# A change to a kernel

A Trainium2 kernel in raw Bass. Each change is traced through the code before it is run; then its result is given, and at the end why.

## The kernel

This version passes the check below.

~~~python
from contextlib import ExitStack
import concourse.bass as bass
from concourse import mybir
LOOKED_UP = 9
def choose_tables(rows):
    small = sorted(sorted(range(len(rows)), key=lambda t: (rows[t], t))[:LOOKED_UP])
    return [t for t in range(len(rows)) if t not in small], small
def pack_groups(places):
    wanted = {7: 24, 5: 18}
    groups, start = [], 0
    for k in range(places // 3):
        height = min(wanted.get(k, 3 * k + 2), places - 1)
        groups.append((start, height, [j for j in range(3 * k, 3 * k + 3) if j > 0]))
        start += height
    return groups
def pair_order(places, features):
    def row(i, j):
        a, b = sorted((features[i], features[j]))
        return a * places - a * (a + 1) // 2 + b - a - 1
    order = []
    for _, _, cols in pack_groups(places):
        for i in range(cols[-1]):
            order += [row(i, j) for j in cols if j > i]
    return order
def dlrm_tower(nc, bottom, ids, id_rows, tables, small_tables, w1, w1_bottom, b1, w2, b2, w3, y_out):
    f32, f32r, i32 = mybir.dt.float32, mybir.dt.float32r, mybir.dt.int32
    ACT = mybir.ActivationFunctionType
    ALU = mybir.AluOpType
    BATCH, D = bottom.shape
    P = 128
    TILE = P
    HALVES = 2
    UNIT = TILE * HALVES
    UNITS = BATCH // UNIT
    SLOTS = 2 * HALVES
    H1, H2 = w1.shape[1], w2.shape[1]
    N1, N2 = H1 // P, H2 // P
    GATHERED, K = len(tables), len(small_tables)
    E = GATHERED + 1
    PLACES = E + K
    FB = 3
    TURNS = -(-E // FB)
    EVAC = HALVES * TURNS + K
    J = PLACES - 1
    ROWS = small_tables[0].shape[0]
    RCH = 8
    RP = ROWS // RCH
    assert RP * RCH == ROWS and RP <= P and all(t.shape[0] == ROWS for t in small_tables)
    HOT = 4
    PIECES = K * RCH // HOT
    RING = 2
    assert RCH == 2 * HOT and PIECES % RING == 0
    Q = 4
    QP = P // Q
    XB = 16
    BANKS = UNIT // Q // XB
    QX = UNIT // Q
    GROUPS = pack_groups(PLACES)
    PACK = 3
    CHUNKS = PACK + 1
    assert sum(h for _, h, _ in GROUPS) == P
    TURNED = 3
    assert EVAC % TURNED == 0
    ctx = ExitStack()
    with ctx:
        def sb(name, shape, dt):
            return ctx.enter_context(nc.sbuf_tensor(name, shape, dt))
        def pb(name, shape):
            return ctx.enter_context(nc.psum_tensor(name, shape, f32))
        def sem(name):
            return ctx.enter_context(nc.semaphore(name))
        emb = [sb(f"emb{s}", [P, E, D], f32) for s in range(SLOTS)]
        idx = [sb(f"idx{s}", [P, GATHERED], i32) for s in range(SLOTS)]
        xt = sb("xt", [P, UNIT, PLACES], f32)
        tab_hi = sb("tab_hi", [RP, K, RCH * D], f32r)
        tab_lo = sb("tab_lo", [RP, K, RCH * D], f32r)
        id_bc = sb("id_bc", [P, K, UNIT], i32)
        hot = sb("hot", [RP, RING, HOT, UNIT], f32r)
        row_i = sb("row_i", [P, RCH], i32)
        gram_sb = sb("gram_sb", [P, J, QX], f32)
        pairs = sb("pairs", [P, Q, PACK, QX], f32)
        pairs_hi = sb("pairs_hi", [P, PACK, UNIT], f32r)
        pairs_lo = sb("pairs_lo", [P, PACK, UNIT], f32r)
        bot_hi = sb("bot_hi", [P, UNIT], f32r)
        bot_lo = sb("bot_lo", [P, UNIT], f32r)
        w1_hi = sb("w1_hi", [P, CHUNKS, H1], f32r)
        w1_lo = sb("w1_lo", [P, CHUNKS, H1], f32r)
        w2_hi = sb("w2_hi", [P, N1, H2], f32r)
        w2_lo = sb("w2_lo", [P, N1, H2], f32r)
        w3_sb = sb("w3_sb", [P, N2], f32)
        b1_sb = sb("b1_sb", [P, N1], f32)
        b2_sb = sb("b2_sb", [P, N2], f32)
        h1_f = sb("h1_f", [P, 2, UNIT], f32)
        h1_hi = sb("h1_hi", [P, N1, UNIT], f32r)
        h1_lo = sb("h1_lo", [P, N1, UNIT], f32r)
        h2_sb = sb("h2_sb", [P, N2, UNIT], f32)
        y_sb = h2_sb[0:1, 0, :]
        ident = sb("ident", [P, P], f32)
        def stage(tensor, at, width):
            flat = tensor[:, :, :].rearrange("p a b -> p (a b)")
            assert (at + width) * 4 <= tensor[:, :, :].free_nbytes()
            return flat[:, at:at + width]
        w1_stage = stage(emb[3], 0, PACK * H1)
        bottom_stage = stage(emb[3], PACK * H1, H1)
        w2_stage = stage(emb[2], 0, N1 * H2)
        spots = ([stage(emb[1], 0, RCH * D), stage(emb[1], RCH * D, RCH * D), stage(emb[2], N1 * H2, RCH * D)]
                 + [stage(xt, n * RCH * D, RCH * D) for n in range(K - 3)])
        tab_stage = [spot[0:RP, :] for spot in spots]
        turned = pb("turned", [P, TURNED, 512])
        grams = pb("grams", [P, 2, 512])
        layer = pb("layer", [P, 2, 512])
        row_of = pb("row_of", [P, 512])
        gathered = [[sem(f"gathered{s}_{g}") for g in range(TURNS)] for s in range(SLOTS)]
        idx_in = [sem(f"idx_in{s}") for s in range(SLOTS)]
        bottom_in = [sem(f"bottom_in{s}") for s in range(SLOTS)]
        stage_zero = sem("stage_zero")
        tab_in = [sem(f"tab_in{t}") for t in range(K)]
        w1_in = sem("w1_in")
        w2_in = sem("w2_in")
        small_in = sem("small_in")
        tab_hi_done = sem("tab_hi_done")
        tab_split = sem("tab_split")
        w_hi_done = sem("w_hi_done")
        w_split = sem("w_split")
        pad_zero = sem("pad_zero")
        ident_zero = sem("ident_zero")
        ident_ready = sem("ident_ready")
        rows_made = sem("rows_made")
        rows_ready = sem("rows_ready")
        tile_begun = sem("tile_begun")
        ids_in = sem("ids_in")
        hot_ready = sem("hot_ready")
        hot_first_used = sem("hot_first_used")
        turned_ready = sem("turned_ready")
        looked_up = sem("looked_up")
        xt_ready = sem("xt_ready")
        bot_hi_ready = sem("bot_hi_ready")
        bot_lo_ready = sem("bot_lo_ready")
        gram_ready = sem("gram_ready")
        gram_out = [sem("gram_out_by_scalar"), sem("gram_out_by_vector")]
        packed = [sem(f"packed{half}") for half in range(2)]
        packed_by_pool = [sem(f"packed_by_pool{half}") for half in range(2)]
        pairs_hi_ready = sem("pairs_hi_ready")
        pairs_lo_ready = sem("pairs_lo_ready")
        layer1_done = sem("layer1_done")
        h1_hi_ready = sem("h1_hi_ready")
        h1_f_ready = sem("h1_f_ready")
        h1_lo_ready = sem("h1_lo_ready")
        layer2_done = sem("layer2_done")
        h2_ready = sem("h2_ready")
        layer3_done = sem("layer3_done")
        y_ready = sem("y_ready")
        y_stored = sem("y_stored")
        y_free = sem("y_free")
        block = ctx.enter_context(nc.Block())
        def places_of(g):
            return range(g * FB, min((g + 1) * FB, E))
        def first(u):
            return isinstance(u, int) and u == 0
        def last_unit(u):
            return isinstance(u, int) and u == UNITS - 1
        LOOKS = [("look", None, t) for t in range(K)]
        TURN0, TURN1 = ([("turn", h, g) for g in range(TURNS)] for h in range(HALVES))
        TURNS_WITH = [TURN0[n:n + 1] for n in range(TURNS)] + [TURN1[0:3], TURN1[3:5], TURN1[5:]]
        ITEMS = [item for look, turns in zip(LOOKS, TURNS_WITH) for item in [look, *turns]]
        assert len(TURNS_WITH) == K and len(ITEMS) == EVAC
        AHEAD = 5
        EARLY = [item for item in ITEMS if item not in TURN1]
        def over_units(engine, step, apart=1):
            pairs_of_units = (UNITS - 1 - apart) // 2
            step(0, 0)
            with engine.Fori(0, pairs_of_units) as v:
                step(v * 2 + 1, 1)
                step(v * 2 + 2, 0)
            for u in range(1 + 2 * pairs_of_units, UNITS):
                step(u, u % 2)
        def fills_of(u):
            if not last_unit(u):
                return [(range(Q), n * XB) for n in range(BANKS)]
            return [(tiles, n * XB) for tiles in (range(0, Q // 2), range(Q // 2, Q)) for n in range(BANKS)]
        def copy_gram(engine, copy, u, n):
            tiles, at = fills_of(u)[n]
            rows = slice(tiles[0] * QP, (tiles[-1] + 1) * QP)
            engine.wait_ge(gram_ready, u * BANKS + n + 1)
            copy(gram_sb[rows, :, at:at + XB],
                 grams[rows, n % 2, 0:XB * J].rearrange("p (x j) -> p j x", j=J)).then_inc(gram_out[n % 2], 1)
        PACKS = [[(group, q) for group in GROUPS for q in tiles] for tiles in ((0, 1), (2, 3))]
        POOL_PACKS = [[p for k, p in enumerate(packs) if k % 5 in (1, 3)] for packs in PACKS]
        def send_packs(engine, packs, done):
            for (start, height, cols), q in packs:
                engine.dma_start(
                    pairs[start:start + height, q, PACK - len(cols):PACK, :].rearrange("p c x -> p (c x)"),
                    gram_sb[q * QP:q * QP + height, cols[0] - 1:cols[-1], :].rearrange("p j x -> p (j x)"),
                ).then_inc(done, 16)
        def all_packed(engine, u):
            for half in range(2):
                by_pool = len(POOL_PACKS[half]) * 16 if last_unit(u) else 0
                engine.wait_ge(packed[half], (u + 1) * len(PACKS[half]) * 16 - by_pool)
                if by_pool:
                    engine.wait_ge(packed_by_pool[half], by_pool)
        @block.sync
        def _(sp):
            def load_tile(t, s):
                sp.dma_start(idx[s][:, :], ids[bass.ds(t * TILE, TILE), :]).then_inc(idx_in[s], 16)
                sp.dma_start(emb[s][:, 0, :], bottom[bass.ds(t * TILE, TILE), :]).then_inc(bottom_in[s], 16)
            sp.sem_inc(y_free, 1)
            load_tile(0, 0)
            sp.dma_start(id_bc[:, :, :], id_rows[:, 0:UNIT].partition_broadcast(P)).then_inc(ids_in, 16)
            for t in range(K):
                sp.dma_start(tab_stage[t], small_tables[t].rearrange("(p c) d -> p (c d)", c=RCH))\
                  .then_inc(tab_in[t], 16)
            sp.dma_start(w2_stage.rearrange("p (k n) -> p k n", k=N1),
                         w2.rearrange("(k p) n -> p k n", p=P)).then_inc(w2_in, 16)
            sp.dma_start(bottom_stage, w1_bottom).then_inc(w1_in, 16)
            sp.dma_start(b1_sb[:, :], b1).then_inc(small_in, 16)
            sp.dma_start(b2_sb[:, :], b2).then_inc(small_in, 16)
            sp.dma_start(w3_sb[:, :], w3).then_inc(small_in, 16)
            sp.wait_ge(tab_split, 2)
            load_tile(1, 1)
            sp.wait_ge(stage_zero, 1)
            at = 0
            for start, _, cols in GROUPS:
                c0 = PACK - len(cols)
                whole, width = cols[0], len(cols)
                sp.dma_start(w1_stage[start:start + whole, c0 * H1:PACK * H1],
                             w1[at:at + whole * width, :].rearrange("(i c) n -> i (c n)", c=width))\
                  .then_inc(w1_in, 16)
                at += whole * width
                for i in range(cols[0], cols[-1]):
                    n = cols[-1] - i
                    sp.dma_start(w1_stage[start + i:start + i + 1, (PACK - n) * H1:PACK * H1],
                                 w1[at:at + n, :].rearrange("(a c) n -> a (c n)", a=1)).then_inc(w1_in, 16)
                    at += n
            sp.wait_ge(tab_split, K)
            sp.wait_ge(w_split, 1)
            load_tile(2, 2)
            sp.wait_ge(w_split, 2)
            load_tile(3, 3)
            def step(u, par):
                more = not isinstance(u, int) or u + 2 < UNITS
                if more:
                    sp.wait_ge(turned_ready, u * HALVES * TURNS + TURNS)
                    load_tile((u + 2) * HALVES, par * HALVES)
                    sp.wait_ge(turned_ready, (u + 1) * HALVES * TURNS)
                    load_tile((u + 2) * HALVES + 1, par * HALVES + 1)
                if not first(u):
                    sp.wait_ge(pairs_lo_ready, u * PACK)
                for half in range(2):
                    if half == 0 or last_unit(u):
                        for by in gram_out:
                            sp.wait_ge(by, (u + 1 + half) * (BANKS // 2))
                    send_packs(sp, [p for p in PACKS[half] if not (last_unit(u) and p in POOL_PACKS[half])],
                               packed[half])
                if not first(u):
                    store(u - 1)
            def store(u):
                sp.wait_ge(y_ready, u + 1)
                sp.dma_start(y_out[bass.ds(u * UNIT, UNIT), :].rearrange("b c -> c b"), y_sb)\
                  .then_inc(y_stored, 16)
                sp.wait_ge(y_stored, (u + 1) * 16)
                sp.sem_inc(y_free, 1)
            over_units(sp, step, apart=3)
            store(UNITS - 1)
        @block.gpsimd
        def _(pool):
            pool.memset(ident[:, :], 0.0).then_inc(ident_zero, 1)
            pool.wait_ge(ident_zero, 1)
            pool.affine_select(out=ident[:, :], in_=ident[:, :], compare_op=ALU.not_equal, fill=1.0,
                               base=0, pattern=[[-1, P]], channel_multiplier=1).then_inc(ident_ready, 1)
            pool.iota(row_i[:, :], pattern=[[1, RCH]], base=0, channel_multiplier=RCH).then_inc(rows_made, 1)
            with pool.Fori(0, UNITS // 2) as v:
                for s in range(SLOTS):
                    pool.wait_ge(idx_in[s], (v + 1) * 16)
                    pool.sem_inc(tile_begun, 1)
                    for g in range(TURNS):
                        for e in places_of(g):
                            if e == 0:
                                continue
                            pool.indirect_dma_start(
                                emb[s][:, e, :], None, tables[e - 1],
                                bass.IndirectOffsetOnAxis(ap=idx[s][:, e - 1:e], axis=0),
                            ).then_inc(gathered[s][g], 16)
            pool.wait_ge(pairs_lo_ready, (UNITS - 1) * PACK)
            for half in range(2):
                for by in gram_out:
                    pool.wait_ge(by, (UNITS + half) * (BANKS // 2))
                send_packs(pool, POOL_PACKS[half], packed_by_pool[half])
        @block.scalar
        def _(act):
            for t in range(K):
                act.wait_ge(tab_in[t], 16)
                nc.scalar.activation(tab_hi[:, t, :], tab_stage[t], ACT.Copy).then_inc(tab_hi_done, 1)
            act.wait_ge(w2_in, 16)
            nc.scalar.activation(w2_hi[:, :, :].rearrange("p k n -> p (k n)"), w2_stage,
                                 ACT.Copy).then_inc(w_hi_done, 1)
            def w1_high():
                act.wait_ge(w1_in, (1 + sum(len(cols) for _, _, cols in GROUPS)) * 16)
                nc.scalar.activation(w1_hi[:, 0:PACK, :].rearrange("p c n -> p (c n)"), w1_stage,
                                     ACT.Copy).then_inc(w_hi_done, 1)
                nc.scalar.activation(w1_hi[:, PACK, :], bottom_stage, ACT.Copy).then_inc(w_hi_done, 1)
                act.wait_ge(small_in, 3 * 16)
            def to_xt(u, n, item):
                kind, h, k = item
                src = turned[:, n % TURNED, :]
                if kind == "turn":
                    act.wait_ge(turned_ready, (u * HALVES + h) * TURNS + k + 1)
                    e = places_of(k)
                    dst = xt[:, h * TILE:(h + 1) * TILE, e[0]:e[-1] + 1]
                    src = src[:, 0:len(e) * P].rearrange("p (e b) -> p b e", b=P)
                else:
                    act.wait_ge(looked_up, u * K + k + 1)
                    dst, src = xt[:, :, E + k], src[:, 0:UNIT]
                nc.scalar.activation(dst, src, ACT.Copy).then_inc(xt_ready, 1)
            def next_ids(u):
                act.wait_ge(hot_ready, (u + 1) * PIECES)
                act.dma_start(id_bc[:, :, :], id_rows[:, bass.ds((u + 1) * UNIT, UNIT)].partition_broadcast(P))\
                   .then_inc(ids_in, 16)
            def gram_copies(u, fills):
                for n in fills:
                    copy_gram(act, lambda out, x: nc.scalar.activation(out, x, ACT.Copy), u, n)
            def pairs_high(u):
                all_packed(act, u)
                for c in range(PACK):
                    nc.scalar.activation(pairs_hi[:, c, :].rearrange("p (q x) -> p q x", q=Q), pairs[:, :, c, :],
                                         ACT.Copy).then_inc(pairs_hi_ready, 1)
            def bottom_high(u):
                if not first(u):
                    act.wait_ge(layer1_done, u * N1)
                nc.scalar.activation(bot_hi[:, :], xt[:, :, 0], ACT.Copy).then_inc(bot_hi_ready, 1)
            def h1_high(u, parts):
                for n in parts:
                    if n >= 2:
                        act.wait_ge(h1_lo_ready, u * N1 + n - 1)
                    act.wait_ge(layer1_done, u * N1 + n + 1)
                    out = layer[:, n % 2, 0:UNIT]
                    nc.scalar.activation(h1_f[:, n % 2, :], out, ACT.Relu, bias=b1_sb[:, n:n + 1])\
                      .then_inc(h1_f_ready, 1)
                    nc.scalar.activation(h1_hi[:, n, :], out, ACT.Relu, bias=b1_sb[:, n:n + 1])\
                      .then_inc(h1_hi_ready, 1)
            def h2_out(u):
                act.wait_ge(y_free, u + 1)
                for m in range(N2):
                    act.wait_ge(layer2_done, u * N2 + m + 1)
                    nc.scalar.activation(h2_sb[:, m, :], layer[:, m % 2, 0:UNIT], ACT.Relu,
                                         bias=b2_sb[:, m:m + 1]).then_inc(h2_ready, 1)
            def y_row(u):
                act.wait_ge(layer3_done, u + 1)
                nc.scalar.activation(y_sb, layer[0:1, 0, 0:UNIT], ACT.Copy).then_inc(y_ready, 1)
            def next_item(u, n):
                if n == 0:
                    act.wait_ge(gram_ready, (u + 1) * BANKS)
                if n == 1:
                    act.wait_ge(bot_lo_ready, u + 1)
                to_xt(u + 1, n, ITEMS[n])
            def step(u, par):
                for n, item in enumerate(EARLY if last_unit(u) else ITEMS):
                    if n < AHEAD:
                        continue
                    if item == LOOKS[-1]:
                        if not last_unit(u):
                            next_ids(u)
                        if not (first(u) or last_unit(u)):
                            pairs_high(u - 1)
                    to_xt(u, n, item)
                if last_unit(u):
                    for n in range(0, 3):
                        to_xt(u, len(EARLY) + n, TURN1[n])
                    act.wait_ge(packed[0], u * len(PACKS[0]) * 16)
                    gram_copies(u, (0,))
                    pairs_high(u - 1)
                    gram_copies(u, (2,))
                    for n in range(3, TURNS):
                        to_xt(u, len(EARLY) + n, TURN1[n])
                    h1_high(u - 1, (0,))
                    gram_copies(u, (4, 6))
                    h1_high(u - 1, (1, 2, 3))
                    bottom_high(u)
                    h2_out(u - 1)
                    return
                if first(u):
                    w1_high()
                else:
                    h1_high(u - 1, (0,))
                gram_copies(u, (0, 2))
                if not first(u):
                    h1_high(u - 1, (1, 2))
                next_item(u, 0)
                if not first(u):
                    h1_high(u - 1, (3,))
                bottom_high(u)
                next_item(u, 1)
                next_item(u, 2)
                if not first(u):
                    h2_out(u - 1)
                next_item(u, 3)
                next_item(u, 4)
                if not first(u):
                    y_row(u - 1)
            act.wait_ge(tab_split, K)
            for n in range(AHEAD):
                to_xt(0, n, ITEMS[n])
            over_units(act, step)
            pairs_high(UNITS - 1)
            y_row(UNITS - 2)
            h1_high(UNITS - 1, range(N1))
            h2_out(UNITS - 1)
            y_row(UNITS - 1)
        @block.vector
        def _(dve):
            nc.vector.memset(w1_stage, 0.0).then_inc(stage_zero, 1)
            nc.vector.memset(pairs[:, :, :, :].rearrange("p q c x -> p (q c x)"), 0.0).then_inc(pad_zero, 1)
            nc.vector.memset(grams[:, 0, :], 0.0).then_inc(pad_zero, 1)
            nc.vector.memset(grams[:, 1, :], 0.0).then_inc(pad_zero, 1)
            dve.wait_ge(rows_made, 1)
            nc.vector.tensor_copy(row_of[:, 0:RCH], row_i[:, :]).then_inc(rows_ready, 1)
            dve.wait_ge(rows_ready, 1)
            def one_hot(u, n):
                t, c = n * HOT // RCH, n * HOT % RCH
                before, unit = (n - RING, u) if n >= RING else (n - RING + PIECES, u - 1)
                if n == 0:
                    dve.wait_ge(ids_in, (u + 1) * 16)
                if not first(u) or before == n - RING:
                    used = looked_up if before % 2 else hot_first_used
                    dve.wait_ge(used, unit * K + before // 2 + 1)
                nc.vector.tensor_tensor(
                    hot[:, n % RING, :, :],
                    id_bc[0:RP, t, :].unsqueeze(1).broadcast_to([RP, HOT, UNIT]),
                    row_of[0:RP, c:c + HOT].unsqueeze(2).broadcast_to([RP, HOT, UNIT]),
                    ALU.is_equal).then_inc(hot_ready, 1)
            for n in range(RING):
                one_hot(0, n)
            for t in range(K):
                dve.wait_ge(tab_hi_done, t + 1)
                nc.vector.tensor_tensor(tab_lo[:, t, :], tab_stage[t], tab_hi[:, t, :].bitcast(f32),
                                        ALU.subtract).then_inc(tab_split, 1)
                if t < 4:
                    one_hot(0, RING + t)
            dve.wait_ge(w_hi_done, 1)
            nc.vector.tensor_tensor(
                w2_lo[:, :, :].rearrange("p k n -> p (k n)"), w2_stage,
                w2_hi[:, :, :].rearrange("p k n -> p (k n)").bitcast(f32), ALU.subtract).then_inc(w_split, 1)
            for n in range(RING + 4, PIECES):
                one_hot(0, n)
            def w1_low():
                dve.wait_ge(w_hi_done, 3)
                nc.vector.tensor_tensor(
                    w1_lo[:, 0:PACK, :].rearrange("p c n -> p (c n)"), w1_stage,
                    w1_hi[:, 0:PACK, :].rearrange("p c n -> p (c n)").bitcast(f32), ALU.subtract)
                nc.vector.tensor_tensor(w1_lo[:, PACK, :], bottom_stage, w1_hi[:, PACK, :].bitcast(f32),
                                        ALU.subtract).then_inc(w_split, 1)
                dve.wait_ge(small_in, 3 * 16)
            def gram_copies(u, fills):
                for n in fills:
                    copy_gram(dve, nc.vector.tensor_copy, u, n)
            def pairs_low(u):
                all_packed(dve, u)
                for c in range(PACK):
                    dve.wait_ge(pairs_hi_ready, u * PACK + c + 1)
                    nc.vector.tensor_tensor(
                        pairs_lo[:, c, :].rearrange("p (q x) -> p q x", q=Q), pairs[:, :, c, :],
                        pairs_hi[:, c, :].rearrange("p (q x) -> p q x", q=Q).bitcast(f32),
                        ALU.subtract).then_inc(pairs_lo_ready, 1)
            def bottom_low(u):
                dve.wait_ge(bot_hi_ready, u + 1)
                nc.vector.tensor_tensor(bot_lo[:, :], xt[:, :, 0], bot_hi[:, :].bitcast(f32),
                                        ALU.subtract).then_inc(bot_lo_ready, 1)
            def h1_low(u, parts):
                for n in parts:
                    dve.wait_ge(h1_f_ready, u * N1 + n + 1)
                    dve.wait_ge(h1_hi_ready, u * N1 + n + 1)
                    nc.vector.tensor_tensor(h1_lo[:, n, :], h1_f[:, n % 2, :], h1_hi[:, n, :].bitcast(f32),
                                            ALU.subtract).then_inc(h1_lo_ready, 1)
            def one_hots(u, pieces):
                for n in pieces:
                    one_hot(u, n)
            def step(u, par):
                if first(u):
                    w1_low()
                else:
                    one_hots(u, range(6, PIECES))
                    if last_unit(u):
                        dve.wait_ge(packed[0], u * len(PACKS[0]) * 16)
                        gram_copies(u, (1,))
                    pairs_low(u - 1)
                if last_unit(u):
                    gram_copies(u, (3,))
                    h1_low(u - 1, (0,))
                    gram_copies(u, (5, 7))
                    h1_low(u - 1, (1, 2, 3))
                    bottom_low(u)
                    return
                if not first(u):
                    h1_low(u - 1, (0,))
                gram_copies(u, (1, 3))
                one_hots(u + 1, (0, 1))
                if not first(u):
                    h1_low(u - 1, (1, 2))
                one_hots(u + 1, (2, 3))
                if not first(u):
                    h1_low(u - 1, (3,))
                bottom_low(u)
                one_hots(u + 1, (4, 5))
            over_units(dve, step)
            pairs_low(UNITS - 1)
            h1_low(UNITS - 1, range(N1))
        @block.tensor
        def _(pe):
            pe.wait_ge(ident_ready, 1)
            pe.wait_ge(pad_zero, 3)
            def turn(u, par, n, h, g):
                s = par * HALVES + h
                if g == 0:
                    pe.wait_ge(bottom_in[s], (u - par) * 8 + 16)
                e = places_of(g)
                pe.wait_ge(gathered[s][g], ((u - par) * 8 + 16) * len([x for x in e if x]))
                for k, place in enumerate(e):
                    last = nc.tensor.transpose(turned[:, n % TURNED, k * P:(k + 1) * P],
                                               emb[s][:, place, :], ident[:, :])
                last.then_inc(turned_ready, 1)
            def look_up(u, n, t):
                out = turned[:, n % TURNED, 0:UNIT]
                if first(u):
                    pe.wait_ge(tab_split, t + 1)
                for c in range(RCH):
                    piece = (t * RCH + c) // HOT
                    if c % HOT == 0:
                        pe.wait_ge(hot_ready, u * PIECES + piece + 1)
                    for tab in (tab_hi, tab_lo):
                        last = nc.tensor.matmul(
                            out, tab[:, t, c * D:(c + 1) * D],
                            hot[:, piece % RING, c % HOT, :],
                            start=(c == 0 and tab is tab_hi), stop=(c == RCH - 1 and tab is tab_lo))
                    if c % HOT == HOT - 1 and c < RCH - 1:
                        last.then_inc(hot_first_used, 1)
                last.then_inc(looked_up, 1)
            def three_passes(out, terms, start=True, stop=True):
                passes = [(w, x) for whi, wlo, xhi, xlo in terms for w, x in ((whi, xhi), (wlo, xhi), (whi, xlo))]
                for n, (w, x) in enumerate(passes):
                    last = nc.tensor.matmul(out, w, x, start=(start and n == 0),
                                            stop=(stop and n == len(passes) - 1))
                return last
            def layer1(u, parts):
                for n in parts:
                    out, cols = layer[:, n % 2, 0:UNIT], slice(n * P, (n + 1) * P)
                    if n == 0:
                        if first(u):
                            pe.wait_ge(w_split, 2)
                        pe.wait_ge(bot_lo_ready, u + 1)
                    if n >= 2:
                        pe.wait_ge(h1_hi_ready, u * N1 + n - 1)
                    three_passes(out, [(w1_hi[:, PACK, cols], w1_lo[:, PACK, cols], bot_hi[:, :], bot_lo[:, :])],
                                 stop=False)
                    for c in range(PACK):
                        if n == 0:
                            pe.wait_ge(pairs_lo_ready, u * PACK + c + 1)
                        last = three_passes(
                            out, [(w1_hi[:, c, cols], w1_lo[:, c, cols], pairs_hi[:, c, :], pairs_lo[:, c, :])],
                            start=False, stop=(c == PACK - 1))
                    last.then_inc(layer1_done, 1)
            def layer2(u):
                pe.wait_ge(h1_hi_ready, u * N1 + N1 - 1)
                for m in range(N2):
                    cols = slice(m * P, (m + 1) * P)
                    for k in range(N1):
                        if m == 0:
                            pe.wait_ge(h1_lo_ready, u * N1 + k + 1)
                        last = three_passes(
                            layer[:, m % 2, 0:UNIT],
                            [(w2_hi[:, k, cols], w2_lo[:, k, cols], h1_hi[:, k, :], h1_lo[:, k, :])],
                            start=(k == 0), stop=(k == N1 - 1))
                    last.then_inc(layer2_done, 1)
            def layer3(u):
                for m in range(N2):
                    pe.wait_ge(h2_ready, u * N2 + m + 1)
                    last = nc.tensor.matmul(layer[0:1, 0, 0:UNIT], w3_sb[:, m:m + 1], h2_sb[:, m, :],
                                            start=(m == 0), stop=(m == N2 - 1))
                last.then_inc(layer3_done, 1)
            def gram(u, fills):
                for n in fills:
                    if not first(u) or n >= 2:
                        pe.wait_ge(gram_out[n % 2], u * (BANKS // 2) + n // 2)
                    tiles, at = fills_of(u)[n]
                    for x in range(XB):
                        for q in tiles:
                            b = q * QX + at + x
                            last = nc.tensor.matmul(
                                grams[QP * q:QP * q + J, n % 2, x * J:(x + 1) * J],
                                xt[:, b, 0:J], xt[:, b, 1:PLACES], start=True, stop=True)
                    last.then_inc(gram_ready, 1)
            def to_xt(u, par, n, item):
                kind, h, k = item
                if not first(u) or n >= TURNED:
                    pe.wait_ge(xt_ready, u * EVAC + n - TURNED + 1)
                if kind == "turn":
                    turn(u, par, n, h, k)
                else:
                    look_up(u, n, k)
            def step(u, par):
                for n, item in enumerate(EARLY if last_unit(u) else ITEMS):
                    if n >= AHEAD:
                        to_xt(u, par, n, item)
                if last_unit(u):
                    for n in range(0, 3):
                        to_xt(u, par, len(EARLY) + n, TURN1[n])
                    pe.wait_ge(xt_ready, u * EVAC + len(EARLY))
                    gram(u, range(BANKS))
                    for n in range(3, TURNS):
                        to_xt(u, par, len(EARLY) + n, TURN1[n])
                    layer1(u - 1, (0,))
                    pe.wait_ge(xt_ready, (u + 1) * EVAC)
                    gram(u, range(BANKS, 2 * BANKS))
                    layer1(u - 1, (1, 2, 3))
                    layer2(u - 1)
                    layer3(u - 1)
                    return
                if not first(u):
                    layer1(u - 1, (0,))
                pe.wait_ge(xt_ready, (u + 1) * EVAC)
                gram(u, range(BANKS))
                if first(u):
                    pe.wait_ge(small_in, 3 * 16)
                    for n in range(AHEAD):
                        to_xt(u + 1, 1 - par, n, ITEMS[n])
                    return
                layer1(u - 1, (1, 2))
                to_xt(u + 1, 1 - par, 0, ITEMS[0])
                layer1(u - 1, (3,))
                to_xt(u + 1, 1 - par, 1, ITEMS[1])
                to_xt(u + 1, 1 - par, 2, ITEMS[2])
                layer2(u - 1)
                to_xt(u + 1, 1 - par, 3, ITEMS[3])
                to_xt(u + 1, 1 - par, 4, ITEMS[4])
                layer3(u - 1)
            for n in range(AHEAD):
                to_xt(0, 0, n, ITEMS[n])
            over_units(pe, step)
            pe.wait_ge(y_ready, UNITS - 1)
            layer1(UNITS - 1, range(N1))
            layer2(UNITS - 1)
            layer3(UNITS - 1)
TABLES = 26
def kernel(**inputs):
    import numpy as np
    import concourse.bacc as bacc
    from concourse.bass_utils import run_bass_kernel_spmd
    nc = bacc.Bacc("TRN2", target_bir_lowering=False, num_devices=1)
    arrays = {}
    def give(name, a):
        a = np.ascontiguousarray(a)
        arrays[name] = a
        return nc.dram_tensor(name, a.shape, mybir.dt.from_np(a.dtype), kind="ExternalInput").ap()
    def columns(a):
        return np.asarray(a).reshape(-1, 128).T
    large, small = choose_tables([inputs[f"tbl_{t}"].shape[0] for t in range(TABLES)])
    features = [0] + [t + 1 for t in large + small]
    places = len(features)
    order = pair_order(places, features)
    ids, w1 = np.asarray(inputs["ids"]), np.asarray(inputs["W_top1"])
    bottom = give("bottom", inputs["r_bottom_output"])
    y = nc.dram_tensor("y", (bottom.shape[0], 1), mybir.dt.float32, kind="ExternalOutput").ap()
    dlrm_tower(
        nc, bottom,
        give("ids_large", ids[:, large]),
        give("ids_small", ids[:, small].T),
        [give(f"tbl_{t}", inputs[f"tbl_{t}"]) for t in large],
        [give(f"tbl_{t}", inputs[f"tbl_{t}"]) for t in small],
        give("w1_pairs", w1[order]),
        give("w1_bottom", w1[len(order):]),
        give("b_top1", columns(inputs["b_top1"])),
        give("w_top2", inputs["W_top2"]),
        give("b_top2", columns(inputs["b_top2"])),
        give("w_top3", columns(inputs["W_top3"])),
        y)
    r = run_bass_kernel_spmd(nc, [arrays], core_ids=[0])
    return r.results[0]["y"]
~~~

## The check

Each version is built for the chip and then run in the instruction-level simulator with its race detector on. The run must end, and the outputs must be finite and agree with the reference within bounds. A version can fail by a data race, a semaphore race, a deadlock, NaN or inf, wrong values, a read of memory that it has not written, or a refusal by the build. The simulator fills memory that was never written with NaN and refuses most reads of bytes that still belong to an earlier tile.

## Change 1, to the kernel above

~~~diff
--- before.py
+++ after.py
@@ -164,7 +164,8 @@
         TURNS_WITH = [TURN0[n:n + 1] for n in range(TURNS)] + [TURN1[0:3], TURN1[3:5], TURN1[5:]]
         ITEMS = [item for look, turns in zip(LOOKS, TURNS_WITH) for item in [look, *turns]]
         assert len(TURNS_WITH) == K and len(ITEMS) == EVAC
-        AHEAD = 5
+        AHEAD = 9
+        PIECES_AHEAD = RCH // HOT * len([item for item in ITEMS[:AHEAD] if item in LOOKS])
         EARLY = [item for item in ITEMS if item not in TURN1]
         def over_units(engine, step, apart=1):
             pairs_of_units = (UNITS - 1 - apart) // 2
@@ -337,21 +338,22 @@
                       .then_inc(h1_f_ready, 1)
                     nc.scalar.activation(h1_hi[:, n, :], out, ACT.Relu, bias=b1_sb[:, n:n + 1])\
                       .then_inc(h1_hi_ready, 1)
-            def h2_out(u):
-                act.wait_ge(y_free, u + 1)
-                for m in range(N2):
-                    act.wait_ge(layer2_done, u * N2 + m + 1)
-                    nc.scalar.activation(h2_sb[:, m, :], layer[:, m % 2, 0:UNIT], ACT.Relu,
-                                         bias=b2_sb[:, m:m + 1]).then_inc(h2_ready, 1)
+            def h2_out(u, m):
+                if m == 0:
+                    act.wait_ge(y_free, u + 1)
+                act.wait_ge(layer2_done, u * N2 + m + 1)
+                nc.scalar.activation(h2_sb[:, m, :], layer[:, m % 2, 0:UNIT], ACT.Relu,
+                                     bias=b2_sb[:, m:m + 1]).then_inc(h2_ready, 1)
             def y_row(u):
                 act.wait_ge(layer3_done, u + 1)
                 nc.scalar.activation(y_sb, layer[0:1, 0, 0:UNIT], ACT.Copy).then_inc(y_ready, 1)
-            def next_item(u, n):
-                if n == 0:
-                    act.wait_ge(gram_ready, (u + 1) * BANKS)
-                if n == 1:
-                    act.wait_ge(bot_lo_ready, u + 1)
-                to_xt(u + 1, n, ITEMS[n])
+            def next_items(u, numbers):
+                for n in numbers:
+                    if n == 0:
+                        act.wait_ge(gram_ready, (u + 1) * BANKS)
+                    if n == 1:
+                        act.wait_ge(bot_lo_ready, u + 1)
+                    to_xt(u + 1, n, ITEMS[n])
             def step(u, par):
                 for n, item in enumerate(EARLY if last_unit(u) else ITEMS):
                     if n < AHEAD:
@@ -375,27 +377,28 @@
                     gram_copies(u, (4, 6))
                     h1_high(u - 1, (1, 2, 3))
                     bottom_high(u)
-                    h2_out(u - 1)
+                    h2_out(u - 1, 0)
+                    h2_out(u - 1, 1)
                     return
                 if first(u):
                     w1_high()
                 else:
                     h1_high(u - 1, (0,))
                 gram_copies(u, (0, 2))
-                if not first(u):
-                    h1_high(u - 1, (1, 2))
-                next_item(u, 0)
-                if not first(u):
-                    h1_high(u - 1, (3,))
+                if first(u):
+                    bottom_high(u)
+                    next_items(u, range(0, AHEAD))
+                    return
+                h1_high(u - 1, (1,))
+                next_items(u, range(0, 1))
+                h1_high(u - 1, (2, 3))
                 bottom_high(u)
-                next_item(u, 1)
-                next_item(u, 2)
-                if not first(u):
-                    h2_out(u - 1)
-                next_item(u, 3)
-                next_item(u, 4)
-                if not first(u):
-                    y_row(u - 1)
+                next_items(u, range(1, 5))
+                h2_out(u - 1, 0)
+                next_items(u, range(5, 7))
+                h2_out(u - 1, 1)
+                next_items(u, range(7, AHEAD))
+                y_row(u - 1)
             act.wait_ge(tab_split, K)
             for n in range(AHEAD):
                 to_xt(0, n, ITEMS[n])
@@ -403,7 +406,8 @@
             pairs_high(UNITS - 1)
             y_row(UNITS - 2)
             h1_high(UNITS - 1, range(N1))
-            h2_out(UNITS - 1)
+            h2_out(UNITS - 1, 0)
+            h2_out(UNITS - 1, 1)
             y_row(UNITS - 1)
         @block.vector
         def _(dve):
@@ -477,7 +481,7 @@
                 if first(u):
                     w1_low()
                 else:
-                    one_hots(u, range(6, PIECES))
+                    one_hots(u, range(PIECES_AHEAD, PIECES))
                     if last_unit(u):
                         dve.wait_ge(packed[0], u * len(PACKS[0]) * 16)
                         gram_copies(u, (1,))
@@ -494,12 +498,14 @@
                 gram_copies(u, (1, 3))
                 one_hots(u + 1, (0, 1))
                 if not first(u):
-                    h1_low(u - 1, (1, 2))
-                one_hots(u + 1, (2, 3))
-                if not first(u):
-                    h1_low(u - 1, (3,))
-                bottom_low(u)
-                one_hots(u + 1, (4, 5))
+                    h1_low(u - 1, (1,))
+                    one_hots(u + 1, (2,))
+                    h1_low(u - 1, (2, 3))
+                    bottom_low(u)
+                    one_hots(u + 1, range(3, PIECES_AHEAD))
+                else:
+                    bottom_low(u)
+                    one_hots(u + 1, range(2, PIECES_AHEAD))
             over_units(dve, step)
             pairs_low(UNITS - 1)
             h1_low(UNITS - 1, range(N1))
@@ -557,18 +563,18 @@
                             out, [(w1_hi[:, c, cols], w1_lo[:, c, cols], pairs_hi[:, c, :], pairs_lo[:, c, :])],
                             start=False, stop=(c == PACK - 1))
                     last.then_inc(layer1_done, 1)
-            def layer2(u):
-                pe.wait_ge(h1_hi_ready, u * N1 + N1 - 1)
-                for m in range(N2):
-                    cols = slice(m * P, (m + 1) * P)
-                    for k in range(N1):
-                        if m == 0:
-                            pe.wait_ge(h1_lo_ready, u * N1 + k + 1)
-                        last = three_passes(
-                            layer[:, m % 2, 0:UNIT],
-                            [(w2_hi[:, k, cols], w2_lo[:, k, cols], h1_hi[:, k, :], h1_lo[:, k, :])],
-                            start=(k == 0), stop=(k == N1 - 1))
-                    last.then_inc(layer2_done, 1)
+            def layer2(u, m):
+                cols = slice(m * P, (m + 1) * P)
+                if m == 0:
+                    pe.wait_ge(h1_hi_ready, u * N1 + N1 - 1)
+                for k in range(N1):
+                    if m == 0:
+                        pe.wait_ge(h1_lo_ready, u * N1 + k + 1)
+                    last = three_passes(
+                        layer[:, m % 2, 0:UNIT],
+                        [(w2_hi[:, k, cols], w2_lo[:, k, cols], h1_hi[:, k, :], h1_lo[:, k, :])],
+                        start=(k == 0), stop=(k == N1 - 1))
+                last.then_inc(layer2_done, 1)
             def layer3(u):
                 for m in range(N2):
                     pe.wait_ge(h2_ready, u * N2 + m + 1)
@@ -595,6 +601,9 @@
                     turn(u, par, n, h, k)
                 else:
                     look_up(u, n, k)
+            def next_items(u, par, numbers):
+                for n in numbers:
+                    to_xt(u + 1, 1 - par, n, ITEMS[n])
             def step(u, par):
                 for n, item in enumerate(EARLY if last_unit(u) else ITEMS):
                     if n >= AHEAD:
@@ -610,7 +619,8 @@
                     pe.wait_ge(xt_ready, (u + 1) * EVAC)
                     gram(u, range(BANKS, 2 * BANKS))
                     layer1(u - 1, (1, 2, 3))
-                    layer2(u - 1)
+                    layer2(u - 1, 0)
+                    layer2(u - 1, 1)
                     layer3(u - 1)
                     return
                 if not first(u):
@@ -619,24 +629,26 @@
                 gram(u, range(BANKS))
                 if first(u):
                     pe.wait_ge(small_in, 3 * 16)
-                    for n in range(AHEAD):
-                        to_xt(u + 1, 1 - par, n, ITEMS[n])
+                    next_items(u, par, range(0, AHEAD))
                     return
-                layer1(u - 1, (1, 2))
-                to_xt(u + 1, 1 - par, 0, ITEMS[0])
+                layer1(u - 1, (1,))
+                next_items(u, par, range(0, 1))
+                layer1(u - 1, (2,))
+                next_items(u, par, range(1, 3))
                 layer1(u - 1, (3,))
-                to_xt(u + 1, 1 - par, 1, ITEMS[1])
-                to_xt(u + 1, 1 - par, 2, ITEMS[2])
-                layer2(u - 1)
-                to_xt(u + 1, 1 - par, 3, ITEMS[3])
-                to_xt(u + 1, 1 - par, 4, ITEMS[4])
+                next_items(u, par, range(3, 5))
+                layer2(u - 1, 0)
+                next_items(u, par, range(5, 7))
+                layer2(u - 1, 1)
+                next_items(u, par, range(7, AHEAD))
                 layer3(u - 1)
             for n in range(AHEAD):
                 to_xt(0, 0, n, ITEMS[n])
             over_units(pe, step)
             pe.wait_ge(y_ready, UNITS - 1)
             layer1(UNITS - 1, range(N1))
-            layer2(UNITS - 1)
+            layer2(UNITS - 1, 0)
+            layer2(UNITS - 1, 1)
             layer3(UNITS - 1)
 TABLES = 26
 def kernel(**inputs):
~~~

### Trace

1. The diff, hunk by hunk.
- `AHEAD` goes from 5 to 9, and `PIECES_AHEAD` is new.
- Scalar: `h2_out` takes one `m` (`h2_sb`, `layer`, `y_free`, `layer2_done`, `h2_ready`), and `next_item` becomes `next_items` (`xt`, `turned`, `xt_ready`).
- Scalar `step`: the last unit calls `h2_out` twice. The first unit does `bottom_high`, then nine items. Middle units get a new order around `h1_high`. The tail calls `h2_out` twice.
- Vector `step`: `one_hots` starts at `PIECES_AHEAD`, and the order of `h1_low`, `one_hots` and `bottom_low` changes (`hot`, `hot_ready`, `h1_lo_ready`).
- Tensor: `layer2` takes one `m`, `next_items` is new, and the order of layer 1, the items and layer 2 changes, including in the last unit and the tail.

2. The constants. With 26 tables and `LOOKED_UP = 9`, K = 9, GATHERED = 17, E = 18, TURNS = 6 and EVAC = 21. PIECES = 9·8/4 = 18, RING = 2, and the parts (0..3) give N1 = 4. ITEMS begins L0, T0.0, L1, T0.1, L2, T0.2, L3, T0.3, L4. The first nine hold 5 looks, so `PIECES_AHEAD` = 2·5 = 10, which are pieces 0 to 9. All nine are in EARLY at the same indices, so the last unit's `n >= AHEAD` filter still meets the remaining items in order.

3. Prologue. Does running nine items before `over_units` starve anyone? The tensor engine at n >= 3 waits `xt_ready` n-2, and the scalar engine evacuates after `tab_split` K. The vector tab loop makes pieces 2 to 5, and piece 5 needs `looked_up` 2, which is L1 at n = 2 and waits for no `xt_ready`. Pieces 6 and up come after all nine `tab_split` increments, when evacuation can run. L4 uses pieces 8 and 9, and piece 9 needs `looked_up` 4, given by L3. The turns read only `emb[0]`, whose load was issued first. Nothing blocks here.

4. Unit 0. The scalar engine now does `bottom_high(0)` before the `gram_ready` wait of item 0. Is its read of `xt[:, :, 0]` ordered after the writes of that place? The preceding `gram_copies(u, (0, 2))` wait for `gram_ready`, and the tensor engine issued those grams after `pe.wait_ge(xt_ready, (u + 1) * EVAC)`, so the writes have completed. Item 1, which overwrites place 0, still waits for `bot_lo_ready` 1. The vector engine does pieces 0 and 1, `bottom_low`, then pieces 2 to 9. The tensor engine runs the nine items with no layer-1 work between them. Piece 9 needs `looked_up` 9+4 = 13, given by L3 of unit 1, which is item 6. Unit 0 ends.

5. Emb reuse. Could the deeper run-ahead upset the sync engine's counts? `turned_ready` still grows in the order tile 0 then tile 1 of each unit, so `u * 12 + 6` means the same six turns as before. That closes.

6. Middle unit, tensor engine, u = 1. The remaining items, `layer1(0, (0,))` and `gram(1)` go first. Then the changed lines run: `layer1(u - 1, (1,))`, `next_items(u, par, range(0, 1))`, `layer1(u - 1, (2,))`, `next_items(u, par, range(1, 3))`, `layer1(u - 1, (3,))`. Items 1 and 2 are T0.0 and L1. In `look_up` for t = 1, piece = (8 + c) // 4, so c = 0 uses piece 2 and c = 4 uses piece 3. With the unit index 2, the waits are `hot_ready` >= 2·18+3 = 39 and then >= 40. Layer 1 part 3 stands after both on this queue.

7. Middle unit, vector engine, same trip. After the gram copies it issues `one_hots(u + 1, (0, 1))`, which brings `hot_ready` to 38. Next come `h1_low(u - 1, (1,))` and `one_hots(u + 1, (2,))`, which gives 39. Then `h1_low(u - 1, (2, 3))`, `bottom_low(u)`, and only after these `range(3, PIECES_AHEAD)`, whose first entry is piece 3 and would give 40. So 40 comes after `h1_low(0)` part 3.

8. What does that part wait for? `dve.wait_ge(h1_f_ready, u * N1 + n + 1)` is 4 for unit 0, n = 3. The scalar engine increments it in `h1_high(u - 1, (2, 3))`, whose n = 3 pass first does `act.wait_ge(layer1_done, u * N1 + n + 1)`, also 4. `layer1_done` 4 is incremented by the last matmul of `layer1(0, (3,))`.

9. Can anything break this ring?
- Tensor: L1's second half waits for `hot_ready` 40, with layer 1 part 3 behind it.
- Vector: `h1_low` part 3 waits for `h1_f_ready` 4, with piece 3 behind it.
- Scalar: `h1_high` part 3 waits for `layer1_done` 4.

The only increment of `hot_ready` is in `one_hot`, and the only one of `layer1_done` is in `layer1`. The Trainium skill lets the tensor queue pull weight loads ahead, but says matmuls start and complete in program order, so part 3 cannot pass L1. The vector and scalar queues are strict FIFO. No branch or extra increment opens the ring.

10. Was the ring there before? The old tensor order was layer 1 (1, 2), item 0, layer 1 (3), then items 1 and 2. L1 therefore came after part 3, and the vector engine made pieces 2 and 3 before `h1_low` (3,). The new tensor order moves L1 ahead of part 3, while the vector engine moves only piece 2 ahead and leaves piece 3 behind.

11. Does a middle unit occur? It needs `first(u)` and `last_unit(u)` both false. BATCH is not printed, but the sync engine's `over_units` with `apart=3` forms (UNITS - 4) // 2 pairs, and the code is written for a dynamic loop over middle units. With any UNITS of 3 or more, trip u = 1 is such a unit.

12. The remaining places, briefly. Splitting `layer2` by m keeps `h1_hi_ready` and `h1_lo_ready` under m = 0, and m = 1 follows on the same queue. `h2_out` keeps `y_free` for m = 0. The interleaved `turned` slots still obey the `xt_ready` waits. These show no earlier fault.

13. Weighing. Steps 6 to 9 give a three-engine cycle that holds on every schedule, first met in unit 1. Nothing certain was found before it in the prologue or unit 0. The forecast is a hang: the tensor engine in L1 of unit 2, the vector engine in `h1_low` part 3 and the scalar engine in `h1_high` part 3 wait on each other for ever.

Verdict before the run: it deadlocks (chance of passing: 3 in 100).

### Result

The version deadlocked.

~~~text
DeadlockException: Deadlock detected!
simulate(): machine quiescent with 24 timeline(s) still parked — deadlock:
  core 0 I-1440: parked on SemWait { wait: SyncWait { sync_type: semaphore, id: 174, ant_name: Some("h1_f_ready"), wait_mode: sem_ge_reg, wait_value: None, wait_reg: Some("DVE_tmp_1437") }, receive_overhead_ns: 11 }
  core 0 I-2819: parked on SemWait { wait: SyncWait { sync_type: semaphore, id: 156, ant_name: Some("hot_ready"), wait_mode: sem_ge_reg, wait_value: None, wait_reg: Some("PE_tmp_2816") }, receive_overhead_ns: 29 }
  core 0 I-4252: parked on SemWait { wait: SyncWait { sync_type: semaphore, id: 179, ant_name: Some("y_ready"), wait_mode: sem_ge_reg, wait_value: None, wait_reg: Some("SP_tmp_158") }, receive_overhead_ns: 0 }
[cut]
~~~

## Trying a fix

Steps 6 to 9 found this fault. The DVE line, parked on h1_f_ready, matches h1_low part 3 waiting for 4; the PE line, on hot_ready, matches L1 waiting for 40. The thresholds sit in registers and the scalar engine's line is likely among those cut. Piece 3 must precede h1_low part 3.

~~~diff
--- before.py
+++ after.py
@@ -500,8 +500,8 @@
                 if not first(u):
                     h1_low(u - 1, (1,))
-                    one_hots(u + 1, (2,))
+                    one_hots(u + 1, (2, 3))
                     h1_low(u - 1, (2, 3))
                     bottom_low(u)
-                    one_hots(u + 1, range(3, PIECES_AHEAD))
+                    one_hots(u + 1, range(4, PIECES_AHEAD))
                 else:
                     bottom_low(u)
~~~

Piece 3 now waits only for L0, which needs pieces 0 and 1 and stands behind layer 1 part 1. L1 then completes and releases part 3. Items 3 and 4 need evacuations that follow bottom_low, already ahead of pieces 4 and 5. Pieces 4 to 9 keep their order, so each trip still makes ten. The risk left is a race that the hang hid in the split layer 2 or the nine-item run-ahead; the counts show none. Chance of passing: 92 in 100.

The patched version passed the check.

The run confirms the cure, not a chip, where it was not run. `h1_low` part 2 now waits behind L0; piece 3 could follow it, or L1 could follow layer 1 part 3, so "must precede" holds only for the tensor order kept. Item 3 waits for item 0's evacuation, before `bottom_low`; only item 4's follows it. A middle trip makes 18 pieces, ten of them ahead. The scalar line was a guess, marked likely.

## Why change 1 failed

The deciding rule comes from the code and the Trainium skill's PSUM page: matmuls start and complete in program order, and vector and scalar queues are strict FIFO. So a wait holds back all the work behind it. Before the change layer 1 part 3 preceded L1, and pieces 2 and 3 preceded `h1_low(u - 1, (3,))`. A chip would hang too; not run.

The trace in hindsight. Steps 6 to 9 decided it. The waits and orders of steps 6, 7 and 9 hold.

Step 8 is false in "whose n = 3 pass first does `act.wait_ge(layer1_done, u * N1 + n + 1)`": for n >= 2 the pass first waits for `h1_lo_ready` u·4 + n - 1, here 2. `h1_low` part 1 meets that, so the ring stands.

Step 10 is false in "leaves piece 3 behind": pieces 2 and 3 both stood ahead of `h1_low` part 3 already, and the change moved piece 3 back behind it.

Step 1 overstates one thing: in the last unit and the tail the tensor order does not change, since `layer2` is only split there into two calls in the same place.

Step 11 rested on an unprinted BATCH; the deadlock and the register-held waits bear out that a loop over middle units is reached. Step 12 found no other fault, and the patched version's pass agrees.

To carry over. When work is moved earlier on one in-order engine, list what it consumes and check that each producer's queue issues that piece before any wait fed by the work it was moved ahead of. Count by half item where one item needs two pieces.
